# A change to a kernel

A Trainium2 kernel in raw Bass for eight cores. Each change is traced through the code before it is run; then its result is given, and at the end why.

## The inputs

From the reference program:

~~~python
kernel_name = 'mk_recurrent_d1_jaxref_1024_afed31'
def setup_inputs(seed: int = 0):
    np.random.seed(seed)
    _w = jnp.asarray
    def _L0_attn_setup():
        import jax, jax.numpy as jnp
        import numpy as np
        EMBED_DIM = 1024
        VALUE_DIM = 2048
        NUM_HEADS = 8
        KEY_DIM = EMBED_DIM // NUM_HEADS
        HEAD_DIM = VALUE_DIM // NUM_HEADS
        EPS = 1e-05
        B, S = (2, 2048)
        def _xavier(k, shape, gain):
            a = gain * np.sqrt(6.0 / (shape[0] + shape[1]))
            return jax.random.uniform(k, shape, jnp.float32, -a, a)
        def _rel_pos(slen):
            lin = jnp.linspace(0.0, 1.0, KEY_DIM // 2)
            angle = jnp.repeat(1.0 / 10000.0 ** lin, 2)
            decay = jnp.log1p(-2.0 ** (-5.0 - jnp.arange(NUM_HEADS, dtype=jnp.float32)))
            idx = jnp.arange(slen, dtype=jnp.float32)
            sin = jnp.sin(idx[:, None] * angle[None, :])
            cos = jnp.cos(idx[:, None] * angle[None, :])
            diff = idx[:, None] - idx[None, :]
            m = jnp.where(diff[None] >= 0, jnp.exp(diff[None] * decay[:, None, None]), 0.0)
            m = m / jnp.sqrt(m.sum(-1, keepdims=True))
            return (sin, cos, m)
        def _rotate_every_two(x):
            x1 = x[..., ::2]
            x2 = x[..., 1::2]
            return jnp.stack((-x2, x1), axis=-1).reshape(x.shape)
        key = jax.random.key(seed)
        ks = jax.random.split(key, 6)
        g = 2.0 ** (-2.5)
        return {'x': jax.random.normal(ks[0], (B, S, EMBED_DIM), jnp.float32), 'wq': _xavier(ks[1], (EMBED_DIM, EMBED_DIM), g), 'wk': _xavier(ks[2], (EMBED_DIM, EMBED_DIM), g), 'wv': _xavier(ks[3], (EMBED_DIM, VALUE_DIM), g), 'wg': _xavier(ks[4], (EMBED_DIM, VALUE_DIM), g), 'wo': _xavier(ks[5], (VALUE_DIM, EMBED_DIM), 1.0)}
    _L0_attn_in = _L0_attn_setup()
    def _L0_ffn_setup():
        import jax, jax.numpy as jnp
        import numpy as np
        INT8_MAX = 127.0
        def _absmax_scale(x, axes):
            amax = jnp.max(jnp.abs(x), axis=axes, keepdims=True)
            return jnp.maximum(amax, 1e-12) / INT8_MAX
        key = jax.random.key(seed)
        k1, k2 = jax.random.split(key)
        lhs = jax.random.normal(k1, (4, 8192, 1024), dtype=jnp.float32)
        rhs = jax.random.normal(k2, (1024, 1024), dtype=jnp.float32)
        return {'lhs': lhs, 'rhs': rhs}
    _L0_ffn_in = _L0_ffn_setup()
    _d = {
        "L0_attn_x": _L0_attn_in["x"],
        "L0_attn_wq": _L0_attn_in["wq"],
        "L0_attn_wk": _L0_attn_in["wk"],
        "L0_attn_wv": _L0_attn_in["wv"],
        "L0_attn_wg": _L0_attn_in["wg"],
        "L0_attn_wo": _L0_attn_in["wo"],
        "L0_ffn_rhs": _L0_ffn_in["rhs"],
    }
    _x0 = _d["L0_attn_x"]
    _d["L0_attn_x"] = jax.random.normal(jax.random.fold_in(jax.random.key(seed), 1), (8, 2048, 1024), dtype=_x0.dtype)
    del _x0
    return _d
~~~

## The kernel

This version passes the check below.

~~~python
import numpy as np
import ml_dtypes
import concourse.bass as bass
import concourse.mybir as mybir
from concourse.bass_utils import run_bass_kernel_spmd
F32 = mybir.dt.float32
BF16 = mybir.dt.bfloat16
U8 = mybir.dt.uint8
AF = mybir.ActivationFunctionType
ALU = mybir.AluOpType
AX = mybir.AxisListType
NCORES = 8
S = 2048
D = 1024
H = 8
NT = 16
NC = 8
NU = 32
MAGIC = 12582912.0
EPS = 1e-5
VW = 264
R0 = 5
X0 = R0 + NC
NXF = 6
_TABLES = None
def _host_tables():
    global _TABLES
    if _TABLES is not None:
        return _TABLES
    m_idx = np.arange(64, dtype=np.float64)
    theta = 10000.0 ** (-m_idx / 63.0)
    t_idx = np.arange(S, dtype=np.float64)
    ang = theta[:, None] * t_idx[None, :]
    cos = np.concatenate([np.cos(ang), np.cos(ang)], axis=0)
    sin = np.concatenate([-np.sin(ang), np.sin(ang)], axis=0)
    d_h = 1.0 - 2.0 ** (-5.0 - np.arange(H, dtype=np.float64))
    msum = (1.0 - d_h[:, None] ** (t_idx[None, :] + 1.0)) / (1.0 - d_h[:, None])
    j = np.arange(128, dtype=np.float64)
    i = np.arange(256, dtype=np.float64)
    msk = np.zeros((128, H, 384), dtype=np.float64)
    for h in range(H):
        msk[:, h, 0:256] = np.where(i[None, :] >= j[:, None], d_h[h] ** (-j[:, None]), 0.0)
        msk[:, h, 256:384] = np.where(j[None, :] >= j[:, None], d_h[h] ** (-(128.0 + j[:, None])), 0.0)
    msk *= 128.0 ** -0.5
    btab = (d_h[:, None] ** (1024.0 - t_idx[None, :])) * 128.0 ** -0.5
    arel = d_h[:, None] ** (t_idx[None, :] % 256.0) / np.sqrt(msum)
    wtab = 1.0 / arel ** 2
    def by_tile(a):
        return a.reshape(H, NT, 128).transpose(2, 0, 1).reshape(128, H * NT)
    cols = np.concatenate([by_tile(btab), by_tile(wtab)], axis=1)
    _TABLES = dict(
        cs=np.ascontiguousarray(np.concatenate([cos, sin], axis=1).astype(ml_dtypes.bfloat16)),
        msk=np.ascontiguousarray(msk.reshape(128, H * 384).astype(ml_dtypes.bfloat16)),
        cols=np.ascontiguousarray(cols.astype(np.float32)),
        ident=np.eye(128, dtype=np.float32),
        identb=np.eye(128, dtype=np.float32).astype(ml_dtypes.bfloat16))
    return _TABLES
D_H = [1.0 - 2.0 ** (-5.0 - h) for h in range(H)]
def rhs_block(u):
    return u - R0 if R0 <= u < R0 + NC else None
def x_rows(u):
    return u - X0 if X0 <= u < X0 + NT else None
def transposes_in_order():
    uses = [("x", i) for i in range(4)]
    for u in range(NU):
        if u >= 1:
            uses.append(("k", u - 1))
        if u < 3:
            uses += [("x", 4 * u + 4), ("x", 4 * u + 5), ("x", 4 * u + 6)]
        if u >= 2:
            uses.append(("z", u - 2))
        if u < 3:
            uses.append(("x", 4 * u + 7))
        if rhs_block(u) is not None:
            uses.append(("r", rhs_block(u)))
    uses += [("q", 0), ("k", NU - 1), ("q", 1), ("z", NU - 2), ("q", 2), ("z", NU - 1)]
    uses += [("q", i) for i in range(3, NT)]
    return uses
T_USES = transposes_in_order()
T_AT = {use: n for n, use in enumerate(T_USES)}
T_DVE = {use: sum(1 for k, _ in T_USES[:n + 1] if k == "k") for n, use in enumerate(T_USES)}
T_ACT = {use: n + 1 - T_DVE[use] for n, use in enumerate(T_USES)}
STAGED = [("x", i) for i in range(NT)] + [("r", n) for n in range(NC)] + [("q", i) for i in range(NT)]
def build_nc():
    nc = bass.Bass("TRN2", target_bir_lowering=False)
    d_x = nc.dram_tensor("x_tm", [S, D], F32, kind="ExternalInput").ap()
    d_wqk = nc.dram_tensor("wqk", [H, 128, 2048], F32, kind="ExternalInput").ap()
    d_wvg = nc.dram_tensor("wvg", [H, 128, 4096], F32, kind="ExternalInput").ap()
    d_wo = nc.dram_tensor("wo", [2 * D, D], F32, kind="ExternalInput").ap()
    d_rhsT = nc.dram_tensor("rhsT", [D, D], F32, kind="ExternalInput").ap()
    d_cs = nc.dram_tensor("cs_in", [128, 2 * S], BF16, kind="ExternalInput").ap()
    d_msk = nc.dram_tensor("msk_in", [128, H * 384], BF16, kind="ExternalInput").ap()
    d_cols = nc.dram_tensor("cols_in", [128, 2 * H * NT], F32, kind="ExternalInput").ap()
    d_id = nc.dram_tensor("ident", [128, 128], F32, kind="ExternalInput").ap()
    d_idb = nc.dram_tensor("identb", [128, 128], BF16, kind="ExternalInput").ap()
    d_out = nc.dram_tensor("out", [S, D], F32, kind="ExternalOutput").ap()
    def sb(name, cols, dtype):
        return nc.alloc_sbuf_tensor(name, [128, cols], dtype).ap()
    xn_r = sb("xn_r", 32768, U8)
    zt_r = sb("zt_r", 65536, U8)
    cs_r = sb("cs_r", 8192, U8)
    wt_r = sb("wt_r", 24576, U8)
    qk_r = sb("qk_r", 4096, U8)
    sw_r = sb("sw_r", 4096, U8)
    rq = sb("rq", 8 * 1024, BF16)
    rsb = sb("rsb", 1024, F32)
    msk = sb("msk", H * 384, BF16)
    cols = sb("cols", 2 * H * NT, F32)
    t1 = sb("t1", 1024, BF16)
    qkr = sb("qkr", 2048, BF16)
    kts = sb("kts", 1024, BF16)
    vt = sb("vt", 8 * VW, BF16)
    gs = sb("gs", 2048, BF16)
    scb = sb("scb", 768, BF16)
    zs = sb("zs", 2048, BF16)
    stb = sb("stb", 2 * VW, BF16)
    sqj = sb("sqj", 256, BF16)
    xs = sb("xs", 2048, F32)
    stg = sb("stg", 2048, BF16)
    qt = sb("qt", 2048, BF16)
    dia = sb("dia", 512, F32)
    ones = sb("ones", 128, F32)
    idf = sb("idf", 128, F32)
    idb = sb("idb", 128, BF16)
    bst = sb("bst", 24, F32)
    mv = sb("mv", 32, F32)
    sm = sb("sm", 160, F32)
    ep = sb("ep", 40, F32)
    xnT = xn_r.bitcast(BF16).rearrange("p (g c t) -> p g c t", g=4, c=8)
    wo = xn_r.bitcast(BF16).rearrange("p (c f) -> p c f", c=16)
    x0 = zt_r.bitcast(F32).rearrange("p (i f) -> p i f", i=16)
    zT = zt_r.bitcast(BF16).rearrange("p (c t) -> p c t", c=16)
    cs = cs_r.bitcast(BF16)
    g2 = cs_r.bitcast(BF16).rearrange("p (s f) -> p s f", s=4)
    xf = wt_r.bitcast(F32).rearrange("p (s f) -> p s f", s=NXF)
    wqk = [wt_r[:, 12288 * k:12288 * k + 4096].bitcast(BF16).rearrange("p (c f) -> p c f", c=8)
           for k in range(2)]
    wvg = [wt_r[:, 12288 * k + 4096:12288 * k + 12288].bitcast(BF16).rearrange("p (c f) -> p c f", c=8)
           for k in range(2)]
    qk = qk_r.bitcast(BF16).rearrange("p (s f) -> p s f", s=2)
    sw = sw_r.bitcast(BF16).rearrange("p (s f) -> p s f", s=2)
    fin = qk_r.bitcast(F32).rearrange("p (s f) -> p s f", s=2)
    gt = sw_r.bitcast(F32).rearrange("p (s f) -> p s f", s=2)
    btab = cols[:, 0:H * NT]
    wtab = cols[:, H * NT:2 * H * NT]
    rsd = sm[:, 0:16]
    xmx = sm[:, 16:32]
    xmn = sm[:, 32:48]
    ls = sm[:, 48:64]
    s3 = sm[:, 64:80]
    ms = sm[:, 80:96]
    tm = sm[:, 96:112]
    hlf = sm[:, 112:128]
    rsc = sm[:, 128:136]
    ric = sm[:, 136:144]
    ram = sm[:, 144:145]
    mean = mv.rearrange("p (i s) -> p i s", s=2)[:, :, 0:1]
    ssq = ep[:, 0:8]
    wcl = ep[:, 8:16]
    ycl = ep[:, 16:24]
    fcl = ep[:, 24:32]
    ps_p = [nc.alloc_psum_tensor(f"psP{k}", [128, 512], F32).ap() for k in range(2)]
    ps_o = [nc.alloc_psum_tensor(f"psO{k}", [128, 512], F32).ap() for k in range(3)]
    ps_c = nc.alloc_psum_tensor("psC", [128, 512], F32).ap()
    ps_s = nc.alloc_psum_tensor("psS", [128, 512], F32).ap()
    ps_t = nc.alloc_psum_tensor("psT", [128, 1024], BF16).ap()
    sem = nc.alloc_semaphore
    s_x0 = [sem(f"x0_in{i}") for i in range(NT)]
    s_idb = sem("identity_in")
    s_col = sem("columns_in")
    s_cs = sem("cos_sin_in")
    s_msk = sem("masks_in")
    s_wqk = [sem("wqk_in0"), sem("wqk_in1")]
    s_wvg = [sem("wvg_in0"), sem("wvg_in1")]
    s_swp = [sem("swapped0"), sem("swapped1")]
    s_sin = [sem("side_in0"), sem("side_in1")]
    s_wo = [sem(f"wo_in{k}") for k in range(4)]
    s_xf = [sem(f"xf_in{k}") for k in range(NXF)]
    s_out = [sem("out_even"), sem("out_odd")]
    s_fill = sem("proj_filled")
    s_tF = sem("psT_filled")
    s_cF = sem("scores_filled")
    s_oF = sem("out_filled")
    s_sF = sem("state_filled")
    s_bF = sem("scale_rows_filled")
    s_fF = sem("ffn_filled")
    s_wF = sem("wo_filled")
    s_drn = sem("proj_drained")
    s_tA = sem("psT_emptied_act")
    s_sq = sem("squares")
    s_st = sem("state_copied")
    s_bD = sem("scale_rows_copied")
    s_g2 = sem("gate_done")
    s_v = sem("dve_step")
    s_init = sem("dve_init")
    s_bn = sem("stats_done")
    s_nrm = sem("normalised")
    s_tD = sem("psT_emptied_dve")
    s_cM = sem("scores_masked")
    s_w = sem("floor_done")
    s_z = sem("z_tile")
    s_rope = sem("roped")
    s_side = sem("side_done")
    s_dia = sem("diag_done")
    s_rq = sem("rhs_rounded")
    s_qn = sem("q_rounded")
    s_fD = sem("ffn_drained")
    s_gt = sem("gated")
    s_p = sem("pool_step")
    s_rs = sem("rstd_done")
    s_f = sem("rms_factor")
    s_fot = sem("out_tile")
    def sync(s):
        for i in range(4):
            s.dma_start(out=x0[:, i, :], in_=d_x[128 * i:128 * i + 128, :]).then_inc(s_x0[i], 16)
        s.dma_start(out=cs[:, :], in_=d_cs).then_inc(s_cs, 16)
        for i in range(4, 8):
            s.dma_start(out=x0[:, i, :], in_=d_x[128 * i:128 * i + 128, :]).then_inc(s_x0[i], 16)
        s.dma_start(out=msk[:, :], in_=d_msk).then_inc(s_msk, 16)
        for i in range(8, NT):
            s.dma_start(out=x0[:, i, :], in_=d_x[128 * i:128 * i + 128, :]).then_inc(s_x0[i], 16)
        for u in range(NU):
            p = u % 2
            s.wait_ge(s_drn, 6 * u + 2)
            if u >= 2:
                s.wait_ge(s_rope, u - 1)
            s.dma_start(out=sw[0:64, p, :], in_=qk[64:128, p, :]).then_inc(s_swp[p], 16)
            s.dma_start(out=sw[64:128, p, :], in_=qk[0:64, p, :]).then_inc(s_swp[p], 16)
            n = u + 1 - R0
            if 0 <= n < NC + NT:
                if n >= 2:
                    s.wait_ge(s_side, n - 1)
                src = d_rhsT[128 * n:128 * n + 128, :] if n < NC else \
                    d_x[128 * (n - NC):128 * (n - NC) + 128, :]
                s.dma_start(out=xs[:, 1024 * (n % 2):1024 * (n % 2) + 1024], in_=src
                            ).then_inc(s_sin[n % 2], 16)
            if u == 28:
                s.wait_ge(s_fill, 6 * 28)
                for i in range(3):
                    s.dma_start(out=xf[:, i, :], in_=d_x[128 * i:128 * i + 128, :]).then_inc(s_xf[i], 16)
        s.wait_ge(s_fill, 6 * NU)
        for i in range(3, NXF):
            s.dma_start(out=xf[:, i, :], in_=d_x[128 * i:128 * i + 128, :]).then_inc(s_xf[i], 16)
        for i in range(NT):
            for hf in range(2):
                s.wait_ge(s_fot, 2 * i + hf + 1)
                s.dma_start(out=d_out[128 * i:128 * i + 128, 512 * hf:512 * hf + 512],
                            in_=xf[:, i % NXF, 512 * hf:512 * hf + 512]).then_inc(s_out[i % 2], 16)
            n = i + NXF - 1
            if i >= 1 and n < NT:
                s.wait_ge(s_out[(i - 1) % 2], 32 * ((i - 1) // 2 + 1))
                s.dma_start(out=xf[:, n % NXF, :], in_=d_x[128 * n:128 * n + 128, :]
                            ).then_inc(s_xf[n % NXF], 16)
        s.wait_ge(s_out[0], 32 * (NT // 2))
        s.wait_ge(s_out[1], 32 * (NT // 2))
    def gpsimd(g):
        npl = [0]
        def step(ins):
            npl[0] += 1
            ins.then_inc(s_p, 1)
        def rstd(i):
            g.wait_ge(s_bn, i + 1)
            step(g.tensor_scalar(rsd[:, i:i + 1], mv[:, 2 * i + 1:2 * i + 2], EPS, None, ALU.add))
            g.wait_ge(s_p, npl[0])
            g.tensor_tensor(rsd[:, i:i + 1], rsd[:, i:i + 1], hlf[:, 0:1], ALU.pow).then_inc(s_rs, 1)
        def factor(n):
            c = (2 * n) % 8
            g.wait_ge(s_w, 2 * n + 2)
            step(g.tensor_tensor(ycl[:, c:c + 2], wcl[:, c:c + 2], ssq[:, c:c + 2], ALU.add))
            g.wait_ge(s_p, npl[0])
            g.tensor_tensor(fcl[:, c:c + 2], ycl[:, c:c + 2], hlf[:, 0:2], ALU.pow).then_inc(s_f, 1)
        g.dma_start(out=wqk[0], in_=d_wqk[0].rearrange("p (c f) -> p c f", c=8)).then_inc(s_wqk[0], 16)
        g.dma_start(out=wvg[0], in_=d_wvg[0].rearrange("p (c f) -> p c f", c=8)).then_inc(s_wvg[0], 16)
        g.wait_ge(s_init, 1)
        for i in range(4):
            rstd(i)
        for u in range(NU + 1):
            if u % 4 == 0 and u < 28:
                h = u // 4 + 1
                if h >= 2:
                    g.wait_ge(s_fill, 6 * u)
                p = h % 2
                g.dma_start(out=wqk[p], in_=d_wqk[h].rearrange("p (c f) -> p c f", c=8)
                            ).then_inc(s_wqk[p], 16)
                g.dma_start(out=wvg[p], in_=d_wvg[h].rearrange("p (c f) -> p c f", c=8)
                            ).then_inc(s_wvg[p], 16)
            if u >= 29:
                k = u - 29
                g.wait_ge(s_fill, 6 * u)
                g.dma_start(out=wo[:, 4 * k:4 * k + 4, :],
                            in_=d_wo[512 * k:512 * k + 512, :].rearrange("(c p) f -> p c f", p=128)
                            ).then_inc(s_wo[k], 16)
            if u >= 1:
                factor(2 * u - 2)
            if u < 3:
                for i in range(4 * u + 4, 4 * u + 8):
                    rstd(i)
            if u >= 1:
                factor(2 * u - 1)
        for i in range(NT):
            for hf in range(2):
                g.wait_ge(s_gt, 2 * i + hf + 1)
                xh = xf[:, i % NXF, 512 * hf:512 * hf + 512]
                g.tensor_add(xh, gt[:, hf, :], xh).then_inc(s_fot, 1)
    def vector(v):
        nv = [0]
        def step(ins):
            nv[0] += 1
            ins.then_inc(s_v, 1)
        def staging_free(kind, i):
            n = STAGED.index((kind, i))
            if n >= 2:
                v.wait_ge(s_tF, T_AT[STAGED[n - 2]] + 1)
            return stg[:, 1024 * (n % 2):1024 * (n % 2) + 1024]
        def stats(i):
            b = bst[:, 12 * (i % 2):12 * (i % 2) + 12]
            v.wait_ge(s_x0[i], 16)
            v.bn_stats(b[:, 0:6], x0[:, i, 0:512])
            step(v.bn_stats(b[:, 6:12], x0[:, i, 512:1024]))
            v.wait_ge(s_v, nv[0])
            v.bn_aggr(mv[:, 2 * i:2 * i + 2], b).then_inc(s_bn, 1)
        def normalise(i):
            dst = staging_free("x", i)
            v.wait_ge(s_rs, i + 1)
            v.tensor_scalar(dst, x0[:, i, :], mv[:, 2 * i:2 * i + 1], rsd[:, i:i + 1],
                            ALU.subtract, ALU.mult).then_inc(s_nrm, 1)
        def x_group(tg):
            for i in range(4 * tg, 4 * tg + 4):
                stats(i)
                if i > 4 * tg:
                    normalise(i - 1)
            normalise(4 * tg + 3)
        def mask(n):
            h = n // 8
            v.wait_ge(s_cF, n + 1)
            v.tensor_tensor(scb[:, 384 * (n % 2):384 * (n % 2) + 384], ps_c[:, 0:384],
                            msk[:, 384 * h:384 * h + 384], ALU.mult).then_inc(s_cM, 1)
        def keys(a):
            p = a % 2
            v.wait_ge(s_tF, T_AT[("k", a)] + 1)
            v.tensor_tensor(kts[:, 512 * p:512 * p + 512].rearrange("p (i f) -> p i f", i=4),
                            ps_t[:, 0:512].rearrange("p (i f) -> p i f", i=4),
                            btab[:, 4 * a:4 * a + 4].unsqueeze(2).to_broadcast([128, 4, 128]),
                            ALU.mult).then_inc(s_tD, 1)
        def floor(t):
            v.wait_ge(s_sq, t + 1)
            sc = ps_o[t % 3][:, 256:257]
            v.scalar_tensor_tensor(wcl[:, t % 8:t % 8 + 1], sc, sc, wtab[:, t:t + 1],
                                   ALU.mult, ALU.max).then_inc(s_w, 1)
        def ztile(t):
            a, i = t // 4, t % 4
            p = a % 2
            v.wait_ge(s_f, t // 2 + 1)
            if i == 0 and a >= 2:
                v.wait_ge(s_tF, T_AT[("z", a - 2)] + 1)
            v.scalar_tensor_tensor(zs[:, 1024 * p + 256 * i:1024 * p + 256 * i + 256],
                                   ps_o[t % 3][:, 0:256], fcl[:, t % 8:t % 8 + 1],
                                   gs[:, 1024 * p + 256 * i:1024 * p + 256 * i + 256],
                                   ALU.mult, ALU.mult).then_inc(s_z, 1)
        def cs_of(u, k):
            o = S * k + 512 * (u % 4)
            return cs[:, o:o + 512].unsqueeze(1).to_broadcast([128, 2, 512])
        def rope_cos(u):
            v.wait_ge(s_drn, 6 * u + 2)
            step(v.tensor_tensor(t1.rearrange("p (b t) -> p b t", b=2),
                                 qk[:, u % 2, :].rearrange("p (b t) -> p b t", b=2),
                                 cs_of(u, 0), ALU.mult))
        def rope_sin(u):
            p = u % 2
            v.wait_ge(s_swp[p], 32 * (u // 2 + 1))
            swt = sw[:, p, :].rearrange("p (b t) -> p b t", b=2)
            step(v.tensor_tensor(swt, swt, cs_of(u, 1), ALU.mult))
            v.wait_ge(s_v, nv[0])
            v.tensor_tensor(qkr[:, 1024 * p:1024 * p + 1024], t1, sw[:, p, :],
                            ALU.add).then_inc(s_rope, 1)
        def side(u):
            n = u - R0
            if not 0 <= n < NC + NT:
                return
            xt = xs[:, 1024 * (n % 2):1024 * (n % 2) + 1024]
            v.wait_ge(s_sin[n % 2], 16 * (n // 2 + 1))
            if n >= NC:
                i = n - NC
                v.reduce_max(xmx[:, i:i + 1], xt, axis=AX.X)
                v.tensor_reduce(xmn[:, i:i + 1], xt, axis=AX.X, op=ALU.min).then_inc(s_side, 1)
                return
            step(v.reduce_max(ram, xt, axis=AX.X, apply_absolute_value=True))
            v.wait_ge(s_v, nv[0])
            step(v.tensor_scalar(rsc[:, n:n + 1], ram, 1e-12, 1.0 / 127.0, ALU.max, ALU.mult))
            v.wait_ge(s_v, nv[0])
            step(v.reciprocal(ric[:, n:n + 1], rsc[:, n:n + 1]))
            v.wait_ge(s_v, nv[0])
            step(v.tensor_scalar(xt, xt, ric[:, n:n + 1], None, ALU.mult))
            dst = staging_free("r", n)
            v.wait_ge(s_v, nv[0])
            step(v.tensor_scalar(dst, xt, MAGIC, MAGIC, ALU.add, ALU.subtract))
            v.wait_ge(s_v, nv[0])
            v.tensor_copy(ram, rsc[:, n:n + 1]).then_inc(s_side, 1)
        def diagonals(g):
            if g:
                v.wait_ge(s_bF, g)
            v.wait_ge(s_v, nv[0])
            for k in range(4):
                ins = v.tensor_scalar(dia[:, 128 * k:128 * k + 128], idf,
                                      rsc[:, 4 * g + k:4 * g + k + 1], None, ALU.mult)
            ins.then_inc(s_dia, 1)
        def row_scales():
            def c3(a):
                return a.rearrange("p (i s) -> p i s", s=1)
            v.wait_ge(s_side, NC + NT)
            v.tensor_tensor(c3(tm), c3(xmx), mean, ALU.subtract)
            step(v.tensor_tensor(c3(xmn), mean, c3(xmn), ALU.subtract))
            v.wait_ge(s_v, nv[0])
            step(v.tensor_tensor(tm, tm, xmn, ALU.max))
            v.wait_ge(s_v, nv[0])
            step(v.tensor_tensor(tm, tm, rsd, ALU.mult))
            v.wait_ge(s_v, nv[0])
            step(v.tensor_scalar(ls, tm, 1e-12, 1.0 / 127.0, ALU.max, ALU.mult))
            v.wait_ge(s_v, nv[0])
            step(v.reciprocal(tm, ls))
            v.wait_ge(s_v, nv[0])
            step(v.tensor_tensor(s3, tm, rsd, ALU.mult))
            v.wait_ge(s_v, nv[0])
            step(v.tensor_tensor(c3(ms), c3(s3), mean, ALU.mult))
        def quantise(i):
            v.wait_ge(s_xf[i % NXF], 16 * (i // NXF + 1))
            v.wait_ge(s_v, nv[0])
            if i:
                v.wait_ge(s_qn, i)
            step(v.tensor_scalar(xs[:, 0:1024], xf[:, i % NXF, :], s3[:, i:i + 1], ms[:, i:i + 1],
                                 ALU.mult, ALU.subtract))
            dst = staging_free("q", i)
            v.wait_ge(s_v, nv[0])
            v.tensor_scalar(dst, xs[:, 0:1024], MAGIC, MAGIC, ALU.add, ALU.subtract).then_inc(s_qn, 1)
        def ffn_drain(i):
            for hf in range(2):
                v.wait_ge(s_fF, 2 * i + hf + 1)
                if i:
                    v.wait_ge(s_g2, 2 * (i - 1) + hf + 1)
                v.tensor_tensor(fin[:, hf, :], ps_p[hf][:, 0:512], rsb[:, 512 * hf:512 * hf + 512],
                                ALU.mult).then_inc(s_fD, 1)
        v.memset(hlf, -0.5)
        v.memset(ones, 1.0)
        v.memset(vt, 0.0).then_inc(s_init, 1)
        for i in range(8):
            if i == 0:
                v.wait_ge(s_init, 1)
            ins = v.memset(vt[:, VW * i + 256:VW * i + 257], 1.0)
        ins.then_inc(s_init, 1)
        x_group(0)
        v.wait_ge(s_col, 32)
        for u in range(NU + 1):
            a = u - 1
            if u == 1:
                v.wait_ge(s_msk, 16)
            if a >= 0:
                mask(2 * a)
                keys(a)
                floor(4 * a)
                floor(4 * a + 1)
            if u == 0:
                v.wait_ge(s_cs, 16)
            if u < NU:
                rope_cos(u)
            if u == NU:
                v.wait_ge(s_bD, 2)
                ffn_drain(0)
            if a >= 0:
                ztile(4 * a)
                ztile(4 * a + 1)
                mask(2 * a + 1)
            if u < 3:
                x_group(u + 1)
            if u < NU:
                rope_sin(u)
            if u == NU:
                ffn_drain(1)
            if a >= 0:
                floor(4 * a + 2)
                floor(4 * a + 3)
            side(u)
            if u == R0 + NC:
                diagonals(0)
            if u == R0 + NC + 1:
                diagonals(1)
            if u == X0 + NT:
                row_scales()
            if u == NU - 2:
                quantise(0)
            if u == NU - 1:
                quantise(1)
            if u == NU:
                quantise(2)
            if a >= 0:
                ztile(4 * a + 2)
                ztile(4 * a + 3)
        ffn_drain(2)
        quantise(3)
        for i in range(NT):
            for hf in range(2):
                n = 2 * i + hf
                v.wait_ge(s_wF, n + 1)
                v.wait_ge(s_g2, n + 1)
                if i:
                    v.wait_ge(s_fot, 2 * (i - 1) + hf + 1)
                v.tensor_tensor(gt[:, hf, :], ps_o[n % 3][:, 0:512],
                                g2[:, i % 4, 512 * hf:512 * hf + 512], ALU.mult).then_inc(s_gt, 1)
            if i + 3 < NT:
                ffn_drain(i + 3)
            if i + 4 < NT:
                quantise(i + 4)
    def scalar(s):
        s.dma_start(out=idb, in_=d_idb).then_inc(s_idb, 16)
        s.dma_start(out=cols, in_=d_cols).then_inc(s_col, 16)
        s.dma_start(out=idf, in_=d_id).then_inc(s_col, 16)
        def empty_psT(use, dst, src):
            s.wait_ge(s_tF, T_AT[use] + 1)
            s.copy(dst, src).then_inc(s_tA, 1)
        def blocks(n):
            return ps_t[:, 0:1024].rearrange("p (c t) -> p c t", c=n)
        def x_tile(i):
            empty_psT(("x", i), xnT[:, i // 4, :, 128 * (i % 4):128 * (i % 4) + 128], blocks(8))
        def z_unit(a):
            h, tg = a // 4, a % 4
            s.wait_ge(s_tF, T_AT[("z", a)] + 1)
            s.activation(zT[:, 2 * h:2 * h + 2, 512 * tg:512 * tg + 512], blocks(2), AF.Copy,
                         scale=EPS ** -0.5).then_inc(s_tA, 1)
        def q_tile(i):
            if i >= 2:
                s.wait_ge(s_fF, 2 * (i - 2) + 2)
            empty_psT(("q", i), qt[:, 1024 * (i % 2):1024 * (i % 2) + 1024], ps_t[:, 0:1024])
        def half(u, b):
            s.wait_ge(s_fill, 6 * u + b + 1)
            if b == 0 and u >= 2:
                s.wait_ge(s_rope, u - 1)
            s.copy(qk[:, u % 2, 512 * b:512 * b + 512], ps_p[b][:, 0:512]).then_inc(s_drn, 1)
        def value_gate(u, k):
            p = u % 2
            b = ps_p[k % 2]
            s.wait_ge(s_fill, 6 * u + 2 + k + 1)
            if u >= 2:
                s.wait_ge(s_z, 4 * (u - 2) + k + 1)
            s.copy(vt[:, VW * (4 * p + k):VW * (4 * p + k) + 256], b[:, 0:256])
            s.activation(gs[:, 1024 * p + 256 * k:1024 * p + 256 * k + 256], b[:, 256:512], AF.Silu
                         ).then_inc(s_drn, 1)
        def squares(t):
            s.wait_ge(s_oF, t + 1)
            if t:
                s.wait_ge(s_sq, t)
            s.activation(sqj, ps_o[t % 3][:, 0:256], AF.Square, scale=1.0 / (16.0 * EPS ** 0.5),
                         accum_out=ssq[:, t % 8:t % 8 + 1]).then_inc(s_sq, 1)
        def state(n):
            h, c = n // 8, n % 8
            if c == 7:
                return
            m = 7 * h + c
            s.wait_ge(s_sF, m + 1)
            s.activation(stb[:, VW * (m % 2):VW * (m % 2) + 257], ps_s[:, 0:257], AF.Copy,
                         scale=float(D_H[h] ** (256.0 * (c + 1) - 1024.0))).then_inc(s_st, 1)
        def silu(i):
            for hf in range(2):
                s.wait_ge(s_fD, 2 * i + hf + 1)
                if i >= 4:
                    s.wait_ge(s_gt, 2 * (i - 4) + hf + 1)
                s.activation(g2[:, i % 4, 512 * hf:512 * hf + 512], fin[:, hf, :], AF.Silu,
                             scale=ls[:, i:i + 1]).then_inc(s_g2, 1)
        for i in range(4):
            x_tile(i)
        s.wait_ge(s_init, 2)
        for u in range(NU):
            a = u - 1
            half(u, 0)
            half(u, 1)
            if a >= 0:
                squares(4 * a)
                squares(4 * a + 1)
                state(2 * a)
            value_gate(u, 0)
            if R0 + NC + 1 <= u < R0 + NC + 3:
                g = u - (R0 + NC + 1)
                s.wait_ge(s_bF, g + 1)
                s.copy(rsb[:, 512 * g:512 * g + 512], ps_c[:, 0:512]).then_inc(s_bD, 1)
            if u < 3:
                x_tile(4 * u + 4)
            value_gate(u, 1)
            if u < 3:
                x_tile(4 * u + 5)
            if a >= 0:
                squares(4 * a + 2)
                squares(4 * a + 3)
                state(2 * a + 1)
            value_gate(u, 2)
            if u < 3:
                x_tile(4 * u + 6)
            if u >= 2:
                z_unit(u - 2)
            value_gate(u, 3)
            if u < 3:
                x_tile(4 * u + 7)
            n = rhs_block(u)
            if n is not None:
                empty_psT(("r", n), rq.rearrange("p (c f) -> p c f", c=8)[:, :, 128 * n:128 * n + 128],
                          blocks(8))
        a = NU - 1
        q_tile(0)
        squares(4 * a)
        squares(4 * a + 1)
        state(2 * a)
        q_tile(1)
        silu(0)
        squares(4 * a + 2)
        squares(4 * a + 3)
        z_unit(NU - 2)
        silu(1)
        q_tile(2)
        z_unit(NU - 1)
        silu(2)
        for i in range(3, NT):
            q_tile(i)
            silu(i)
    def tensor(t):
        nT = [0]
        def claim_psT(use):
            n = nT[0]
            assert T_USES[n] == use, (n, use, T_USES[n])
            if n:
                last = T_USES[n - 1]
                if last[0] == "k":
                    t.wait_ge(s_tD, T_DVE[last])
                else:
                    t.wait_ge(s_tA, T_ACT[last])
            nT[0] += 1
        def transpose_blocks(use, srcs):
            claim_psT(use)
            for j, src in enumerate(srcs):
                ins = t.transpose(ps_t[:, 128 * j:128 * j + 128], src, idb)
            ins.then_inc(s_tF, 1)
        def staged(kind, i):
            n = STAGED.index((kind, i))
            b = stg[:, 1024 * (n % 2):1024 * (n % 2) + 1024]
            transpose_blocks((kind, i), [b[:, 128 * c:128 * c + 128] for c in range(NC)])
        def x_tile(i):
            t.wait_ge(s_nrm, i + 1)
            staged("x", i)
        def z_unit(a):
            p = a % 2
            t.wait_ge(s_z, 4 * a + 4)
            transpose_blocks(("z", a), [zs[:, 1024 * p + 256 * i + 128 * c:1024 * p + 256 * i + 128 * c + 128]
                                        for c in range(2) for i in range(4)])
        def fill(u, k):
            h, tg = u // 4, u % 4
            n = 6 * u + k
            b = ps_p[k % 2]
            if n >= 2:
                t.wait_ge(s_drn, n - 1)
            if tg == 0 and k == 0:
                t.wait_ge(s_wqk[h % 2], 16 * (h // 2 + 1))
            if tg == 0 and k == 2:
                t.wait_ge(s_wvg[h % 2], 16 * (h // 2 + 1))
            if h == 0 and k == 0:
                t.wait_ge(s_tA, T_ACT[("x", 4 * tg + 3)])
            for c in range(NC):
                if k < 2:
                    ins = t.matmul(b[:, 0:512], wqk[h % 2][:, c, 128 * k:128 * k + 128],
                                   xnT[:, tg, c, :], start=(c == 0), stop=(c == NC - 1))
                else:
                    ins = t.matmul(b[:, 0:512], xnT[:, tg, c, 128 * (k - 2):128 * (k - 2) + 128],
                                   wvg[h % 2][:, c, :], start=(c == 0), stop=(c == NC - 1))
            ins.then_inc(s_fill, 1)
        def scores(a, c):
            n = 2 * a + c
            q = qkr[:, 1024 * (a % 2):1024 * (a % 2) + 512]
            k = qkr[:, 1024 * (a % 2) + 512:1024 * (a % 2) + 1024]
            if n:
                t.wait_ge(s_cM, n)
            if c == 0:
                t.wait_ge(s_rope, a + 1)
            t.matmul(ps_c[:, 0:256], k[:, 256 * c:256 * c + 128], q[:, 256 * c:256 * c + 256],
                     start=True, stop=True)
            t.matmul(ps_c[:, 256:384], k[:, 256 * c + 128:256 * c + 256],
                     q[:, 256 * c + 128:256 * c + 256], start=True, stop=True).then_inc(s_cF, 1)
        def keys(a):
            o = 1024 * (a % 2) + 512
            transpose_blocks(("k", a), [qkr[:, o + 128 * i:o + 128 * i + 128] for i in range(4)])
        def outputs(a, c):
            h, tg = a // 4, a % 4
            n = 2 * a + c
            cc = 2 * tg + c
            p = a % 2
            sc = scb[:, 384 * (n % 2):384 * (n % 2) + 384]
            if c == 0:
                t.wait_ge(s_drn, 6 * a + 6)
            if cc:
                t.wait_ge(s_st, 7 * h + cc)
            for i in range(2):
                m = 4 * a + 2 * c + i
                o = ps_o[m % 3][:, 0:257]
                if m >= 3:
                    t.wait_ge(s_z, m - 2)
                if cc:
                    sl = VW * ((7 * h + cc - 1) % 2)
                    t.matmul(o, qkr[:, 1024 * p + 256 * c + 128 * i:1024 * p + 256 * c + 128 * i + 128],
                             stb[:, sl:sl + 257], start=True, stop=False)
                if i == 0:
                    t.wait_ge(s_cM, n + 1)
                for j in range(i + 1):
                    vo = VW * (4 * p + 2 * c + j)
                    so = 128 * i if j == 0 else 256
                    ins = t.matmul(o, sc[:, so:so + 128], vt[:, vo:vo + 257],
                                   start=(cc == 0 and j == 0), stop=(j == i))
                ins.then_inc(s_oF, 1)
        def state(a, c):
            h, tg = a // 4, a % 4
            cc = 2 * tg + c
            p = a % 2
            if cc == 7:
                return
            if 7 * h + cc:
                t.wait_ge(s_st, 7 * h + cc)
            if c == 0:
                t.wait_ge(s_tD, T_DVE[("k", a)])
            for j in range(2):
                ko = 512 * p + 128 * (2 * c + j)
                vo = VW * (4 * p + 2 * c + j)
                ins = t.matmul(ps_s[:, 0:257], kts[:, ko:ko + 128], vt[:, vo:vo + 257],
                               start=(cc == 0 and j == 0), stop=(cc == 6 and j == 1),
                               skip_group_check=True)
            ins.then_inc(s_sF, 1)
        def scale_rows(g):
            t.wait_ge(s_dia, g + 1)
            t.wait_ge(s_cM, 2 * (R0 + NC + 1 + g) - 1)
            for k in range(4):
                ins = t.matmul(ps_c[:, 128 * k:128 * k + 128], ones, dia[:, 128 * k:128 * k + 128],
                               start=True, stop=True)
            ins.then_inc(s_bF, 1)
        def ffn(i, hf):
            if hf == 0:
                t.wait_ge(s_tA, T_ACT[("q", i)])
            if i:
                t.wait_ge(s_fD, 2 * (i - 1) + hf + 1)
            for c in range(NC):
                ins = t.matmul(ps_p[hf][:, 0:512], qt[:, 1024 * (i % 2) + 128 * c:1024 * (i % 2) + 128 * c + 128],
                               rq[:, 1024 * c + 512 * hf:1024 * c + 512 * hf + 512],
                               start=(c == 0), stop=(c == NC - 1))
            ins.then_inc(s_fF, 1)
        def q_tile(i):
            t.wait_ge(s_qn, i + 1)
            staged("q", i)
        t.wait_ge(s_idb, 16)
        for i in range(4):
            x_tile(i)
        for u in range(NU):
            a = u - 1
            fill(u, 0)
            if a >= 0:
                scores(a, 0)
                keys(a)
            fill(u, 1)
            if a >= 0:
                outputs(a, 0)
                state(a, 0)
            fill(u, 2)
            if R0 + NC + 1 <= u < R0 + NC + 3:
                scale_rows(u - (R0 + NC + 1))
                t.wait_ge(s_bD, u - (R0 + NC + 1) + 1)
            if a >= 0:
                scores(a, 1)
            if u < 3:
                x_tile(4 * u + 4)
            fill(u, 3)
            if u < 3:
                x_tile(4 * u + 5)
            if a >= 0:
                outputs(a, 1)
                state(a, 1)
            fill(u, 4)
            if u < 3:
                x_tile(4 * u + 6)
            if u >= 2:
                z_unit(u - 2)
            fill(u, 5)
            if u < 3:
                x_tile(4 * u + 7)
            n = rhs_block(u)
            if n is not None:
                t.wait_ge(s_side, n + 1)
                staged("r", n)
        a = NU - 1
        q_tile(0)
        t.wait_ge(s_drn, 6 * NU)
        ffn(0, 0)
        scores(a, 0)
        keys(a)
        ffn(0, 1)
        outputs(a, 0)
        state(a, 0)
        q_tile(1)
        ffn(1, 0)
        scores(a, 1)
        ffn(1, 1)
        outputs(a, 1)
        z_unit(NU - 2)
        q_tile(2)
        ffn(2, 0)
        ffn(2, 1)
        z_unit(NU - 1)
        for k in range(4):
            t.wait_ge(s_wo[k], 16)
        t.wait_ge(s_tA, T_ACT[("z", NU - 1)])
        for i in range(NT):
            for hf in range(2):
                n = 2 * i + hf
                if n >= 3:
                    t.wait_ge(s_gt, n - 2)
                for c in range(16):
                    ins = t.matmul(ps_o[n % 3][:, 0:512], zT[:, c, 128 * i:128 * i + 128],
                                   wo[:, c, 512 * hf:512 * hf + 512],
                                   start=(c == 0), stop=(c == 15))
                ins.then_inc(s_wF, 1)
            if i + 3 < NT:
                q_tile(i + 3)
                ffn(i + 3, 0)
                ffn(i + 3, 1)
    with nc.Block() as block:
        block.sync(sync)
        block.gpsimd(gpsimd)
        block.vector(vector)
        block.scalar(scalar)
        block.tensor(tensor)
    return nc
_NC_CACHE = None
def kernel(L0_attn_x, L0_attn_wq, L0_attn_wk, L0_attn_wv, L0_attn_wg,
           L0_attn_wo, L0_ffn_rhs):
    global _NC_CACHE
    tabs = _host_tables()
    if _NC_CACHE is None:
        _NC_CACHE = build_nc()
    nc = _NC_CACHE
    x = np.asarray(L0_attn_x, dtype=np.float32)
    wo = np.ascontiguousarray(np.asarray(L0_attn_wo, dtype=np.float32))
    rhsT = np.ascontiguousarray(np.asarray(L0_ffn_rhs, dtype=np.float32).T)
    def halves(w):
        w = np.asarray(w, dtype=np.float32).reshape(NC, 128, H, 64, 2)
        return w.transpose(2, 1, 0, 4, 3).reshape(H, 128, NC, 128)
    def wide(w):
        return np.asarray(w, dtype=np.float32).reshape(NC, 128, H, 256).transpose(2, 1, 0, 3)
    wqk = np.ascontiguousarray(np.concatenate([halves(L0_attn_wq), halves(L0_attn_wk)], axis=3)
                               ).reshape(H, 128, 2048)
    wvg = np.ascontiguousarray(np.concatenate([wide(L0_attn_wv), wide(L0_attn_wg)], axis=3)
                               ).reshape(H, 128, 4096)
    in_maps = []
    for c in range(NCORES):
        in_maps.append(dict(x_tm=np.ascontiguousarray(x[c]), wqk=wqk, wvg=wvg, wo=wo, rhsT=rhsT,
                            cs_in=tabs["cs"], msk_in=tabs["msk"], cols_in=tabs["cols"],
                            ident=tabs["ident"], identb=tabs["identb"]))
    res = run_bass_kernel_spmd(nc, in_maps, core_ids=list(range(NCORES)))
    return np.stack([res.results[c]["out"] for c in range(NCORES)])
~~~

## The check

Each version is built for the chip and then run in the instruction-level simulator with its race detector on. The run must end, and the outputs must be finite and agree with the reference within bounds. A version can fail by a data race, a semaphore race, a deadlock, NaN or inf, wrong values, a read of memory that it has not written, or a refusal by the build. The simulator fills memory that was never written with NaN and refuses most reads of bytes that still belong to an earlier tile.

## Change 1, to the kernel above

~~~diff
--- before.py
+++ after.py
@@ -71,10 +71,10 @@
             uses.append(("z", u - 2))
         if u < 3:
             uses.append(("x", 4 * u + 7))
-        if rhs_block(u) is not None:
-            uses.append(("r", rhs_block(u)))
-    uses += [("q", 0), ("k", NU - 1), ("q", 1), ("z", NU - 2), ("q", 2), ("z", NU - 1)]
-    uses += [("q", i) for i in range(3, NT)]
+        if rhs_block(u - 1) is not None:
+            uses.append(("r", rhs_block(u - 1)))
+    uses += [("q", 0), ("k", NU - 1), ("q", 1), ("z", NU - 2), ("q", 2), ("q", 3), ("z", NU - 1)]
+    uses += [("q", i) for i in range(4, NT)]
     return uses
 T_USES = transposes_in_order()
 T_AT = {use: n for n, use in enumerate(T_USES)}
@@ -456,6 +456,8 @@
             if a >= 0:
                 mask(2 * a)
                 keys(a)
+                if u == NU:
+                    quantise(2)
                 floor(4 * a)
                 floor(4 * a + 1)
             if u == 0:
@@ -466,9 +468,9 @@
                 v.wait_ge(s_bD, 2)
                 ffn_drain(0)
             if a >= 0:
+                mask(2 * a + 1)
                 ztile(4 * a)
                 ztile(4 * a + 1)
-                mask(2 * a + 1)
             if u < 3:
                 x_group(u + 1)
             if u < NU:
@@ -490,12 +492,11 @@
             if u == NU - 1:
                 quantise(1)
             if u == NU:
-                quantise(2)
+                quantise(3)
             if a >= 0:
                 ztile(4 * a + 2)
                 ztile(4 * a + 3)
         ffn_drain(2)
-        quantise(3)
         for i in range(NT):
             for hf in range(2):
                 n = 2 * i + hf
@@ -597,25 +598,27 @@
             value_gate(u, 3)
             if u < 3:
                 x_tile(4 * u + 7)
-            n = rhs_block(u)
+            n = rhs_block(u - 1)
             if n is not None:
                 empty_psT(("r", n), rq.rearrange("p (c f) -> p c f", c=8)[:, :, 128 * n:128 * n + 128],
                           blocks(8))
         a = NU - 1
         q_tile(0)
+        q_tile(1)
         squares(4 * a)
         squares(4 * a + 1)
         state(2 * a)
-        q_tile(1)
+        z_unit(NU - 2)
         silu(0)
+        q_tile(2)
         squares(4 * a + 2)
         squares(4 * a + 3)
-        z_unit(NU - 2)
         silu(1)
-        q_tile(2)
+        q_tile(3)
+        silu(2)
         z_unit(NU - 1)
-        silu(2)
-        for i in range(3, NT):
+        silu(3)
+        for i in range(4, NT):
             q_tile(i)
             silu(i)
     def tensor(t):
@@ -781,44 +784,50 @@
             fill(u, 5)
             if u < 3:
                 x_tile(4 * u + 7)
-            n = rhs_block(u)
+            n = rhs_block(u - 1)
             if n is not None:
                 t.wait_ge(s_side, n + 1)
                 staged("r", n)
         a = NU - 1
         q_tile(0)
+        scores(a, 0)
+        keys(a)
         t.wait_ge(s_drn, 6 * NU)
         ffn(0, 0)
-        scores(a, 0)
-        keys(a)
+        q_tile(1)
         ffn(0, 1)
         outputs(a, 0)
         state(a, 0)
-        q_tile(1)
+        z_unit(NU - 2)
         ffn(1, 0)
         scores(a, 1)
+        q_tile(2)
         ffn(1, 1)
         outputs(a, 1)
-        z_unit(NU - 2)
-        q_tile(2)
         ffn(2, 0)
+        q_tile(3)
         ffn(2, 1)
-        z_unit(NU - 1)
-        for k in range(4):
-            t.wait_ge(s_wo[k], 16)
-        t.wait_ge(s_tA, T_ACT[("z", NU - 1)])
         for i in range(NT):
+            if i == 12:
+                t.wait_ge(s_tA, T_ACT[("z", NU - 1)])
             for hf in range(2):
                 n = 2 * i + hf
                 if n >= 3:
                     t.wait_ge(s_gt, n - 2)
+                elif n < 2:
+                    t.wait_ge(s_z, 4 * NU - 1 + n)
+                if n == 1:
+                    z_unit(NU - 1)
+                elif hf == 1 and i + 3 < NT:
+                    q_tile(i + 3)
                 for c in range(16):
+                    if n == 0 and c % 4 == 0:
+                        t.wait_ge(s_wo[c // 4], 16)
                     ins = t.matmul(ps_o[n % 3][:, 0:512], zT[:, c, 128 * i:128 * i + 128],
                                    wo[:, c, 512 * hf:512 * hf + 512],
                                    start=(c == 0), stop=(c == 15))
                 ins.then_inc(s_wF, 1)
             if i + 3 < NT:
-                q_tile(i + 3)
                 ffn(i + 3, 0)
                 ffn(i + 3, 1)
     with nc.Block() as block:
~~~

### Trace

1. Hunks in order.
   - `transposes_in_order`: ("r", n) is consumed at u = n+6 instead of n+5; the tail becomes q0, k31, q1, z30, q2, q3, z31, q4 onward. This feeds T_AT, T_DVE, T_ACT.
   - vector: `quantise(2)` goes after `keys(31)`; `mask(2a+1)` goes ahead of `ztile(4a)`; `quantise(3)` moves into u = 32. Touches scb, psC, xs, stg, s_cM, s_qn.
   - scalar: the r copy is a unit later; tail order is q0, q1, squares 124/125, state 62, z30, silu 0, q2, squares 126/127, silu 1, q3, silu 2, z31, silu 3.
   - tensor: r transposes a unit later; tail reordered; z31 and the wo waits go into the output loop, with new s_z waits, and the z31 drain wait goes to i == 12.

2. Does the `claim_psT` assertion hold? Tensor order within u is keys, x 4u+4 to 4u+6, z(u-2), x 4u+7, r(u-6), matching the list. Tail: q0, k31, q1, z30, q2, q3. In the loop n=1 does z31, and `elif` skips q at i=0; i=1 does q4, i=12 does q15. That equals the list, with no q tile missing or doubled. ACT empties q0, q1, z30, q2, q3, z31, q4: the non-k order, so every T_ACT count names the right copy.

3. r delay. u=6 takes r0, u=13 takes r7. `t.wait_ge(s_side, n + 1)` needs DVE `side(n+5)`, one DVE unit earlier; that unit needs only tensor work of its own unit, already issued. The stg overwrite: r2 is written at DVE u=7 after s_tF for r0, transposed at tensor u=6. r7 waits for r5 (tensor u=11) at DVE u=12. q0 (index 24) waits for r6, q1 for r7. Next psT use after r is `keys(u-1)`, whose claim waits for ACT's copy at the end of the previous unit. rq is first read by ffn(0,0), which waits for T_ACT of q0, past all r copies. Ordered throughout.

4. Can `mask(2a+1)` before `ztile(4a)` make a cycle? mask waits `s_cF` 2a+2, from scores(a,1). Before it the tensor queue holds outputs(a,0), whose waits are s_z 4a-2 and 4a-1 (previous unit), s_cM 2a+1 (mask(2a), done), s_drn and s_st of earlier units; then fill(u,2), needing half(u,0). None needs ztile(4a).
   At u=14 and 15 scale_rows stands before scores(a,1): it waits s_dia from the previous DVE unit and s_cM 27 = mask(26) at u=14, s_cM 29 = mask(28) at u=15. Then s_bD waits for ACT, which passes squares(4a), squares(4a+1), state(2a) and value_gate(u,0); those need outputs(a,0) and older s_z values. No cycle. outputs(a,1) needs s_z 4a+1 at its second tile, which ztile(4a) supplies after the mask.
   For u<3, x_group follows the mask, and tensor issues scores(a,1) ahead of x_tile(4u+4).
   scb: slot n%2 was read by outputs of n-2, issued before scores n. The Trainium skill says matmuls start and complete in program order, so s_cF n+1 covers that read.

5. Tail, DVE and PE together. PE: q0 (s_qn 1), scores(31,0) needs s_cM 62 and s_rope 32 from DVE u=31; keys waits ACT's q0. s_drn 192 then guards ffn(0,0) overwriting psP0. DVE: mask(62), keys(31), quantise(2). The last needs s_tF of q0, s_xf[2], s_qn 2: all earlier. PE: q1 needs s_tD of k31; ffn(0,1); outputs(31,0) with s_st 55, s_z 122/123, s_cM 63; state(31,0).
   ACT q1, squares 124/125, state(62) on s_sF 56. DVE floors, ffn_drain(0) on s_fF 1 and 2, both issued. PE z30 needs s_z 124 (DVE u=31) and ACT's q1. ffn(1,0) needs s_fD 1; scores(31,1) needs s_cM 63. DVE mask(63) follows. No loop here.

6. Second half. PE q2: s_qn 3, claim on ACT's z30, which lies after state(62), already fed. ffn(1,1) needs s_fD 2. outputs(31,1): s_st 56; tile 127 needs s_z 125 = ztile(124), run after mask(63). ACT q2 waits s_fF 2 for its qt slot. squares 126/127 follow outputs. DVE ffn_drain(1) needs s_fF 4 and s_g2 1, 2 from silu(0), earlier in ACT. PE ffn(2,0) needs s_fD 3. quantise(3) needs s_sq 128 through the floors and s_xf[3], loaded after s_fill 192; its stg slot waits on q1. PE q3 needs s_qn 4. ACT reaches q3 after silu(1), fed by ffn_drain(1). ffn(2,1) needs s_fD 4. DVE ffn_drain(2) needs s_fF 6 and s_g2 4. This finishes too.

7. Are the psO banks free for the output matmuls? n=0 takes psO0, last used by tile 126; `t.wait_ge(s_z, 4 * NU - 1 + n)` is 127, so ztile(126) has read it, and the ACT square and floor lie upstream of that ztile. n=1 takes psO1, tile 127, wait 128. n=2 takes psO2, tile 125, covered by 128. From n=3, s_gt n-2 covers the drain.

8. zT without the old z31 wait. Row tile i reads columns 128i to 128i+127. z31 writes chunks 14 and 15, columns 1536 to 2047: read only from i=12, where `t.wait_ge(s_tA, T_ACT[("z", NU - 1)])` stands. z30 (columns 1024 to 1535) is covered by q2's claim, and z28 and z29 come earlier in the same s_tA count. Disjoint before i=12.

9. wo: at n=0, c=0,4,8,12 wait s_wo[0] to s_wo[3] before the four chunks are read; n≥1 follows in order. Pool's last wo load waits s_fill 192, then factor(62); it blocks nothing needed for it.

10. z31 at n=1: s_z 128 equals the full set; claim waits ACT's q3. ACT takes z31 after silu(2), fed by ffn_drain(2), ahead of DVE's loop. silu(3) needs ffn_drain(3), which DVE runs after gt 0 and 1 and after ffn(3) on PE; ffn(3) needs T_ACT of q3 and s_fD 5, 6. Then quantise(4).

11. Steady loop: PE at i=1, n=3 waits s_gt 1, then q4 needs s_qn 5, from DVE iteration 0; the claim is z31. ACT q4 follows silu(3) and needs s_fF 6. Middle, i=6: q9 needs quantise(9), issued at the end of DVE iteration 5, whose ffn_drain(8) is fed by PE iteration 5. Its xf slot 3 reload comes from sync i=4. Last, i=12: q15 from DVE iteration 11. For i≥13 no q remains. DVE waits s_wF of n=3 only after quantise(4), so no cycle arises. qt slots wait on s_fF of i-2.

12. The xs rewrite in quantise(2) and (3) waits s_qn 2 and 3, the completed reads. fin rewrites wait s_g2. New waits are monotone thresholds on counters whose increments are ordered by their single producing engine. Operands keep their engines and shapes.

13. No fault was found. The riskiest access is the first output matmul into psO0 and zT while z31 is unfinished; the s_z 127 wait closes the bank, and the i == 12 wait closes the columns. The forecast is that this version passes.

Verdict before the run: it passes the check (chance of passing: 92 in 100).

### Result

The version passed the check. It also gave the right result on a Trainium2 chip.

## Why change 1 passed

A near version failed with a data race:

~~~text
PsumBankConflict: PSUM bank conflict (core 0): PE WRITE(psO0) and the earlier DVE READ(psO0) both use PSUM bank 2, partitions 0-31, and nothing orders them: the earlier instruction is DVE instruction #630 and engine PE is only synchronized with DVE instructions through #629.
[cut]
~~~

From that version to this one:

~~~diff
--- before.py
+++ after.py
@@ -815,4 +815,6 @@
                 if n >= 3:
                     t.wait_ge(s_gt, n - 2)
+                elif n < 2:
+                    t.wait_ge(s_z, 4 * NU - 1 + n)
                 if n == 1:
                     z_unit(NU - 1)
~~~

The easiest place to break was the first output matmul. At n = 0 it writes `ps_o[0]`, the bank of tile 126 (126 % 3 = 0), which `ztile(126)` on the Vector engine reads.

Before the change, `z_unit(NU - 1)` stood ahead of the loop, and its `t.wait_ge(s_z, 4 * a + 4)` (128) covered every ztile. The change moves that call to n = 1. The new `t.wait_ge(s_z, 4 * NU - 1 + n)` is 127 at n = 0, so `ztile(126)` has finished reading.

The near version lacks only these two lines. The wait that then takes PE furthest along the Vector queue before that matmul is `t.wait_ge(s_qn, i + 1)` in `q_tile(3)`, value 4, set by the end of `quantise(3)`. The Vector queue runs `ztile(126)` right after `quantise(3)`. Counting the Vector engine's compute instructions in the printed code from 1, the last step of `quantise(3)` is #629 and `ztile(126)` is #630, which fits the message's psO0, bank 2.

The rule is in the Trainium skill's PSUM page and in the message: two engines on one bank and quadrant must be ordered. At n = 1 the added 128 repeats what `z_unit(NU - 1)` waits for. The near version was not run on a chip.

The trace in hindsight. Step 7 decided it: bank psO0, tile 126, s_z 127 at n = 0, with psO1 and psO2 covered by 128. The result settles the doubts about cycles in the reordered tail (steps 5, 6, 10, 11) and about zT columns 1536 to 2047 before i = 12 (step 8). No step rested on a left-out line; the forecast named the access that the near version then failed on.

To carry over. When a call that also carried a wait is moved later past the first write to a PSUM bank, list every reader that wait covered and check that each earlier write to the same bank still stands behind a wait that covers the last reader.
